# Rotary embedding from one Q/K projection with a half-partition swap on the vector engine, and a reordered first-half item schedule

A Trainium2 kernel in raw Bass, reviewed for correctness before it was run.

## The reference

~~~python
import numpy as np
import jax
import jax.numpy as jnp
def _softmax(x, axis=-1):
    return jax.nn.softmax(x, axis=axis)
def _gelu(x):
    return jax.nn.gelu(x, approximate=True)
def _silu(x):
    return jax.nn.silu(x)
def _sigmoid(x):
    return jax.nn.sigmoid(x)
def _layernorm(x, axis=-1, eps=1e-05):
    m = jnp.mean(x, axis=axis, keepdims=True)
    v = jnp.var(x, axis=axis, keepdims=True)
    return (x - m) / jnp.sqrt(v + eps)
def _scatter_add(tgt, idx, src, axis=0):
    return tgt.at[idx].add(src)
def _segment_sum(src, seg, n):
    return jax.ops.segment_sum(src, seg, n)
kernel_name = 'mk_sandwich_d1_jaxref_r4_a15259'
def setup_inputs(seed: int=0):
    np.random.seed(seed)
    _w = jnp.asarray
    def _L0_attn_setup():
        import jax, jax.numpy as jnp
        import numpy as np
        D_MODEL = 256
        NHEAD = 16
        HEAD_DIM = D_MODEL // NHEAD
        def _rope(x, sin, cos):
            half = x.shape[-1] // 2
            x1, x2 = (x[..., :half], x[..., half:])
            rotated = jnp.concatenate([-x2, x1], axis=-1)
            return x * cos + rotated * sin
        key = jax.random.key(seed)
        ks = jax.random.split(key, 9)
        s = 0.02
        x = jax.random.normal(ks[0], (2, 512, D_MODEL), dtype=jnp.float32)
        Wq = jax.random.normal(ks[1], (D_MODEL, D_MODEL), dtype=jnp.float32) * s
        bq = jnp.zeros((D_MODEL,), jnp.float32)
        Wk = jax.random.normal(ks[2], (D_MODEL, D_MODEL), dtype=jnp.float32) * s
        bk = jnp.zeros((D_MODEL,), jnp.float32)
        Wv = jax.random.normal(ks[3], (D_MODEL, D_MODEL), dtype=jnp.float32) * s
        bv = jnp.zeros((D_MODEL,), jnp.float32)
        Wo = jax.random.normal(ks[4], (D_MODEL, D_MODEL), dtype=jnp.float32) * s
        bo = jnp.zeros((D_MODEL,), jnp.float32)
        return {'x': x, 'Wq': Wq, 'bq': bq, 'Wk': Wk, 'bk': bk, 'Wv': Wv, 'bv': bv, 'Wo': Wo, 'bo': bo}
    _L0_attn_in = _L0_attn_setup()
    def _L0_ffn_setup():
        import jax, jax.numpy as jnp
        import numpy as np
        D_MODEL = 256
        H_SHARED = 512
        H_ROUTED = 256
        N_EXPERTS = 8
        TOP_K = 2
        key = jax.random.key(seed)
        ks = jax.random.split(key, 8)
        B, T = (2, 512)
        sc_d = 1.0 / np.sqrt(D_MODEL)
        sc_hs = 1.0 / np.sqrt(H_SHARED)
        sc_hr = 1.0 / np.sqrt(H_ROUTED)
        return {'x': jax.random.normal(ks[0], (B, T, D_MODEL), dtype=jnp.float32), 'router_w': jax.random.normal(ks[1], (N_EXPERTS, D_MODEL), dtype=jnp.float32) * sc_d, 'router_bias': jnp.zeros((N_EXPERTS,), dtype=jnp.float32), 'sw1': jax.random.normal(ks[2], (D_MODEL, H_SHARED), dtype=jnp.float32) * sc_d, 'sw3': jax.random.normal(ks[3], (D_MODEL, H_SHARED), dtype=jnp.float32) * sc_d, 'sw2': jax.random.normal(ks[4], (H_SHARED, D_MODEL), dtype=jnp.float32) * sc_hs, 'ew1': jax.random.normal(ks[5], (N_EXPERTS, D_MODEL, H_ROUTED), dtype=jnp.float32) * sc_d, 'ew2': jax.random.normal(ks[6], (N_EXPERTS, H_ROUTED, D_MODEL), dtype=jnp.float32) * sc_hr}
    _L0_ffn_in = _L0_ffn_setup()
    _d = {'L0_attn_x': _L0_attn_in['x'], 'L0_attn_Wq': _L0_attn_in['Wq'], 'L0_attn_bq': _L0_attn_in['bq'], 'L0_attn_Wk': _L0_attn_in['Wk'], 'L0_attn_bk': _L0_attn_in['bk'], 'L0_attn_Wv': _L0_attn_in['Wv'], 'L0_attn_bv': _L0_attn_in['bv'], 'L0_attn_Wo': _L0_attn_in['Wo'], 'L0_attn_bo': _L0_attn_in['bo'], 'L0_ffn_router_w': _L0_ffn_in['router_w'], 'L0_ffn_router_bias': _L0_ffn_in['router_bias'], 'L0_ffn_sw1': _L0_ffn_in['sw1'], 'L0_ffn_sw3': _L0_ffn_in['sw3'], 'L0_ffn_sw2': _L0_ffn_in['sw2'], 'L0_ffn_ew1': _L0_ffn_in['ew1'], 'L0_ffn_ew2': _L0_ffn_in['ew2']}
    _x0 = _d['L0_attn_x']
    _d['L0_attn_x'] = jax.random.normal(jax.random.fold_in(jax.random.key(seed), 1), (32, 512, 256), dtype=_x0.dtype)
    del _x0
    return _d
def reference(L0_attn_x, L0_attn_Wq, L0_attn_bq, L0_attn_Wk, L0_attn_bk, L0_attn_Wv, L0_attn_bv, L0_attn_Wo, L0_attn_bo, L0_ffn_router_w, L0_ffn_router_bias, L0_ffn_sw1, L0_ffn_sw3, L0_ffn_sw2, L0_ffn_ew1, L0_ffn_ew2):
    def _L0_attn_ref(x, Wq, bq, Wk, bk, Wv, bv, Wo, bo):
        import jax, jax.numpy as jnp
        import numpy as np
        D_MODEL = 256
        NHEAD = 16
        HEAD_DIM = D_MODEL // NHEAD
        def _rope(x, sin, cos):
            half = x.shape[-1] // 2
            x1, x2 = (x[..., :half], x[..., half:])
            rotated = jnp.concatenate([-x2, x1], axis=-1)
            return x * cos + rotated * sin
        B, L, D = x.shape
        H, Dh = (NHEAD, HEAD_DIM)
        q = (x @ Wq.T + bq).reshape(B, L, H, Dh)
        k = (x @ Wk.T + bk).reshape(B, L, H, Dh)
        v = (x @ Wv.T + bv).reshape(B, L, H, Dh)
        inv_freq = 1.0 / 10000.0 ** (jnp.arange(0, Dh, 2, dtype=jnp.float32) / Dh)
        t = jnp.arange(L, dtype=jnp.float32)
        freqs = jnp.einsum('i,j->ij', t, inv_freq)
        emb = jnp.concatenate([freqs, freqs], axis=-1)
        cos = jnp.cos(emb)[None, :, None, :]
        sin = jnp.sin(emb)[None, :, None, :]
        q = _rope(q, sin, cos)
        k = _rope(k, sin, cos)
        scores = jnp.einsum('bqhd,bkhd->bhqk', q, k) / jnp.sqrt(jnp.float32(Dh))
        attn = jax.nn.softmax(scores, axis=-1)
        out = jnp.einsum('bhqk,bkhd->bqhd', attn, v).reshape(B, L, D)
        return out @ Wo.T + bo
    def _L0_ffn_ref(x, router_w, router_bias, sw1, sw3, sw2, ew1, ew2):
        import jax, jax.numpy as jnp
        import numpy as np
        D_MODEL = 256
        H_SHARED = 512
        H_ROUTED = 256
        N_EXPERTS = 8
        TOP_K = 2
        B, T, C = x.shape
        xf = x.reshape(-1, C)
        shared_out = jax.nn.silu(xf @ sw1) * (xf @ sw3) @ sw2
        s = jax.nn.sigmoid((xf @ router_w.T).astype(jnp.float32))
        sel_scores = s + router_bias.astype(jnp.float32)
        _, topk_idx = jax.lax.top_k(sel_scores, TOP_K)
        s_sel = jnp.take_along_axis(s, topk_idx, axis=1)
        denom = s_sel.sum(axis=1, keepdims=True)
        gates = jnp.where(denom > 1e-09, s_sel / (denom + 1e-09), 1.0 / TOP_K).astype(x.dtype)
        one_hot = jax.nn.one_hot(topk_idx, N_EXPERTS, dtype=x.dtype)
        comb = jnp.einsum('nke,nk->ne', one_hot, gates)
        h = jax.nn.gelu(jnp.einsum('nd,edh->neh', xf, ew1), approximate=False)
        y = jnp.einsum('neh,ehd->ned', h, ew2)
        routed_out = jnp.einsum('ned,ne->nd', y, comb)
        return (shared_out + routed_out).reshape(B, T, C)
    x = L0_attn_x
    x = x + _layernorm(_L0_attn_ref(_layernorm(x, axis=-1), L0_attn_Wq, L0_attn_bq, L0_attn_Wk, L0_attn_bk, L0_attn_Wv, L0_attn_bv, L0_attn_Wo, L0_attn_bo), axis=-1)
    x = x + _layernorm(_L0_ffn_ref(_layernorm(x, axis=-1), L0_ffn_router_w, L0_ffn_router_bias, L0_ffn_sw1, L0_ffn_sw3, L0_ffn_sw2, L0_ffn_ew1, L0_ffn_ew2), axis=-1)
    return x
_drawn_inputs = setup_inputs
def setup_inputs(seed=0):
    import zlib
    import numpy as np
    out = dict(_drawn_inputs(seed))
    spreads = {'L0_attn_bq': (0.0, 0.7),
     'L0_attn_bk': (0.0, 0.8),
     'L0_attn_bv': (0.0, 0.1),
     'L0_attn_bo': (0.0, 0.1),
     'L0_ffn_router_bias': (0.0, 0.1)}
    factors = {'L0_attn_Wq': 3.175, 'L0_attn_Wk': 3.162}
    for name, (base, spread) in spreads.items():
        noise = np.random.default_rng([zlib.crc32(name.encode()), seed]).standard_normal(out[name].shape)
        drawn = base * np.exp(spread * noise) if base else spread * noise
        out[name] = jnp.asarray(drawn.astype(out[name].dtype))
    for name, factor in factors.items():
        out[name] = (out[name] * factor).astype(out[name].dtype)
    return out
~~~

## The kernel before

This version passed the check below.

Parts that the change does not touch are left out, as marked.

~~~python
import concourse.bass as bass
from concourse import mybir
from contextlib import ExitStack
F32 = mybir.dt.float32
F16 = mybir.dt.float16
U32 = mybir.dt.uint32
ACT = mybir.ActivationFunctionType
ALU = mybir.AluOpType
AX = mybir.AxisListType
NB, L, D = 32, 512, 256
H, DH = 16, 16
HS, HR, NE = 512, 256, 8
P = 128
NT = L // P
KT = D // P
MS = HS // P
MR = HR // P
EPS = 1e-5
WS = 64.0
SM = float(DH) ** -0.5
QK0 = 0
WV0 = QK0 + KT * 4 * D
WO0 = WV0 + KT * D
SA0 = WO0 + KT * D
SB0 = SA0 + KT * HS
SD0 = SB0 + KT * HS
EU0 = SD0 + MS * D
ED0 = EU0 + NE * KT * HR
RW0 = ED0 + NE * MR * D
WCOLS = RW0 + KT * NE
NCH = 8
CH = WCOLS // NCH
assert CH * NCH == WCOLS and CH <= 4 * L
NS = H * 2
NQ = 16
KR = 66
FIRST_HALF = (
    ["OT3", "V0", "V1", "DS0", "AT0", "AT1", "DS1", "D0", "WO0", "WO1", "LNO1", "D1", "D2", "LNO2", "D3", "LNC1",
     "D4", "D5", "LNC2", "D6", "XT0", "XT1"]
    + [f"D{n}" for n in range(7, 16)] + ["LNF1", "U0", "U1", "LNF2"] + [f"U{n}" for n in range(2, 16)]
    + [f"S{n}" for n in range(2 * MS)] + ["LNA1", "MT", "LNA2"]
)
BETWEEN = {1: ["XA0"], 2: ["XA1"], 3: ["RT"], 4: ["Q0"], 5: ["Q1", "GATE"], 6: ["OT0", "Q2"], 7: ["Q3"], 8: ["Q4"],
           9: ["Q5"], 10: ["OT1", "Q6"], 11: ["Q7"], 14: ["OT2"]}
SCORES_OVER = 42
def stage_of(item):
    if item[:2] in ("OT",):
        return "c" if item == "OT3" else "b"
    if item[0] == "V" or item == "MT":
        return "b"
    if item[0] == "D" or item[:3] == "LNF":
        return "d"
    if item[:2] == "XA" or item[0] == "Q" or item[:3] == "LNA":
        return "a"
    return "c"
SHIFT = {"a": 1, "b": 0, "c": -1, "d": -2}
USES_BANK = ("OT", "V", "DS", "AT", "D", "WO", "XT", "U", "S", "MT", "XA", "RT", "Q")
def uses_bank(item):
    return not item.startswith("LN") and item != "GATE"
def first_half():
    done = 0
    for n, item in enumerate(FIRST_HALF):
        upto = min(NS, (n + 1) * NS // SCORES_OVER)
        yield range(done, upto), item
        done = upto
class Step:
# ... lines 67 to 77 left out
    def count(self, stage, per, c):
        return self.i * per + (SHIFT[stage] * per + c)
    def first(self, stage):
        return self.at + SHIFT[stage] == 0
    def bank(self, item):
# ... lines 83 to 96 left out
LOOP = (2, NB - 2)
def walk(eng, body):
    every = steps()
    for s in every:
        if s.at < LOOP[0] or s.at > LOOP[1]:
            body(s)
        elif s.at == LOOP[0]:
            with eng.Fori(LOOP[0], LOOP[1] + 1) as i:
                body(Step(i, s.at, s.base, list(s.used)))
def block_program(nc, x, wall, bqk, rows, tabs, iota, ident, zeros, out):
    ctx = ExitStack()
    with ctx:
        def sb(name, shape, dt):
            return ctx.enter_context(nc.sbuf_tensor(name, shape, dt))
        def sem(name):
            return ctx.enter_context(nc.semaphore(name))
        w_hi = sb("w_hi", [P, WCOLS], F16)
        w_lo = sb("w_lo", [P, WCOLS], F16)
        ident32 = sb("ident32", [P, P], F32)
        ident16 = sb("ident16", [P, P], F16)
        bqk_sb = sb("bqk_sb", [P, 8], F32)
        rows_sb = sb("rows_sb", [P, 2 * D + NE], F32)
        tabs_sb = sb("tabs_sb", [P, 2, L], F32)
        iota_sb = sb("iota_sb", [P, NE], F32)
        minus_half = sb("minus_half", [P, NT], F32)
        bv_b, bo_b, rb_b = rows_sb[:, 0:D], rows_sb[:, D:2 * D], rows_sb[:, 2 * D:]
        xin = sb("xin", [P, NT, D], F32)
        xnT_h = sb("xnT_h", [P, KT, L], F16)
        xnT_l = sb("xnT_l", [P, KT, L], F16)
        rope = sb("rope", [P, 2, L], F32)
        hid = rope
        rot_h = sb("rot_h", [P, 2, 2, L], F16)
        rot_l = sb("rot_l", [P, 2, 2, L], F16)
        qS = sb("qS", [P, H, L], F16)
        kS = sb("kS", [P, H, L], F16)
        vaug = sb("vaug", [P, NT, H, 32], F32)
        negm = sb("negm", [P, NT, H], F32)
        mcols = sb("mcols", [P, NT, 2 * H], F16)
        mrows = sb("mrows", [2 * H, L], F16)
# ... lines 136 to 165 left out
        psum = ctx.enter_context(nc.psum_tensor("psum", [P, 8 * L], F32))
# ... lines 167 to 206 left out
        A_, O_, C_, F_ = range(4)
        REP = 9 * 16
        NLN = 2 * NT + 1
        GST = 25
        block = ctx.enter_context(nc.Block())
        @block.sync
        def _(sp):
# ... lines 214 to 226 left out
            def body(s):
                if s.has["a"]:
                    src = seq(x, s, "a")
                    if not s.first("a"):
                        sp.wait_ge(xT_hi, s.count("a", KT, 0))
                    sp.dma_start(xin[:, :, :], src).then_inc(x_loaded, 16)
                if s.has["d"]:
# ... lines 234 to 241 left out
                if s.has["b"]:
# ... lines 243 to 245 left out
                    sp.dma_start(x1[:, :, :], src).then_inc(xres_loaded, 16)
                    sp.wait_ge(emptied[s.bank("MT")], s.nth("MT"))
                    for r in range(2):
                        sp.dma_start(qS[64 + r:65 + r, :, :], mrows[H * r:H * (r + 1), :]).then_inc(m_loaded, 16)
                if s.has["a"]:
                    for half in range(2):
                        hs = slice(8 * half, 8 * half + 8)
                        if s.has["b"]:
                            sp.wait_ge(scoresT_full, s.count("b", 2 * NQ, NQ * (half + 1)))
                        sp.dma_start(qS[64:66, hs, :], zeros).then_inc(rep_done[half], 16)
                        sp.wait_ge(rope_lo, s.count("a", 4, 2 * half + 2))
                        for r in range(4):
                            sp.dma_start(qS[DH * r:DH * (r + 1), hs, :],
                                         (rot_h, rot_l, rot_h, rot_l)[r][:, 0, half, :]).then_inc(rep_done[half], 16)
                            sp.dma_start(kS[DH * r:DH * (r + 1), hs, :],
                                         (rot_h, rot_h, rot_l, rot_l)[r][:, 1, half, :]).then_inc(rep_done[half], 16)
            walk(sp, body)
            sp.wait_ge(stored, 16 * NB)
        @block.tensor
        def _(pe):
# ... lines 266 to 274 left out
            def claim(s, item):
                if s.refills(item):
                    pe.wait_ge(emptied[s.bank(item)], s.nth(item) - 1)
                return bank(s.bank(item)), filled[s.bank(item)]
            def features(s, item, w0, width, kts, xh, xl):
                dst, sig = claim(s, item)
                three(dst, [(w_hi[:, w0 + kt * width:w0 + kt * width + P], w_lo[:, w0 + kt * width:w0 + kt * width + P],
                             xh[:, kt, :], xl[:, kt, :]) for kt in range(kts)]).then_inc(sig, 1)
            def tokens(s, item, tp, w0, kts, xh, xl, k0=0):
                dst, sig = claim(s, item)
                for u in range(2):
                    t = 2 * tp + u
                    last = three(dst[:, u * D:(u + 1) * D],
                                 [(xh[:, k0 + k, t * P:(t + 1) * P], xl[:, k0 + k, t * P:(t + 1) * P],
                                   w_hi[:, w0 + k * D:w0 + (k + 1) * D], w_lo[:, w0 + k * D:w0 + (k + 1) * D])
                                  for k in range(kts)])
                last.then_inc(sig, 1)
            def turned(s, item, src):
                dst, sig = claim(s, item)
                for t in range(NT):
                    last = nc.tensor.transpose(dst[:, t * P:(t + 1) * P], src(t), ident32[:, :])
                last.then_inc(sig, 1)
            def scores(s, n):
                h = n // 2
                if n % 16 == 0:
                    pe.wait_ge(rep_done[n // 16], s.count("b", REP, REP))
                if n >= 2:
                    pe.wait_ge(scores_max, s.count("b", NS, n - 1))
                elif not s.first("b"):
                    pe.wait_ge(exp_done, s.count("b", NS, n - 1))
                for u in range(2):
                    q0 = (2 * (n % 2) + u) * P
                    last = mm(pair(n)[:, u * L:(u + 1) * L], qS[0:KR, h, q0:q0 + P], kS[0:KR, h, :],
                              start=True, stop=True)
                last.then_inc(scores_full, 1)
            def scoresT(s, n, p):
                g, kt = n // 4, n % 4
# ... lines 312 to 318 left out
                for u in range(2):
                    h = 4 * g + 2 * p + u
                    last = mm(pair(m)[:, u * L:(u + 1) * L], kS[0:KR, h, kt * P:(kt + 1) * P], qS[0:KR, h, :],
                              start=True, stop=True)
                last.then_inc(scoresT_full, 1)
            def weighted(s, n):
                g, kt = n // 4, n % 4
                if n == 0:
                    pe.wait_ge(emptied[s.bank("V1")], s.nth("V1"))
                if kt == 0 and not (g == 0 and s.first("b")):
                    pe.wait_ge(oT_ready, s.count("b", 4, g))
                pe.wait_ge(exp_done, s.count("b", NS, 2 * n + 2))
                for j in range(4):
                    last = mm(pv[32 * j:32 * j + 32, :], vaug[:, kt, 4 * g + j, :], probs[:, n % 2, j, :],
                              start=(kt == 0), stop=(kt == 3))
                last.then_inc(pv_done, 1)
            def item_pe(s, item):
                if item[:2] == "OT":
# ... lines 337 to 339 left out
                elif item[:2] == "AT":
                    kt = int(item[2:])
                    pe.wait_ge(emptied[s.bank("OT3")], s.nth("OT3"))
                    turned(s, item, lambda t: tok[:, t, kt * P:(kt + 1) * P])
                elif item[:2] == "XT":
# ... lines 345 to 353 left out
                elif item[:2] == "WO":
                    for kt in range(KT):
                        pe.wait_ge(emptied[s.bank(f"AT{kt}")], s.nth(f"AT{kt}"))
                    tokens(s, item, int(item[2:]), WO0, KT, cT_h, cT_l)
                elif item[:2] == "DS":
                    pe.wait_ge(h_lo, s.count("d", NE * MR + MS, NE * MR + MS))
                    tokens(s, item, int(item[2:]), SD0, MS, sh_h, sh_l)
                elif item[0] == "D":
                    e, tp = divmod(int(item[1:]), 2)
                    tokens(s, item, tp, ED0 + e * MR * D, MR, eh_h, eh_l, MR * e)
                elif item[0] == "U":
                    e, m = divmod(int(item[1:]), MR)
                    if item == "U0":
                        for kt in range(KT):
                            pe.wait_ge(emptied[s.bank(f"XT{kt}")], s.nth(f"XT{kt}"))
                    features(s, item, EU0 + e * KT * HR + m * P, HR, KT, cT_h, cT_l)
                elif item[0] == "S":
                    m, ab = divmod(int(item[1:]), 2)
                    features(s, item, (SA0, SB0)[ab] + m * P, HS, KT, cT_h, cT_l)
                elif item[0] == "Q":
                    n = int(item[1:])
                    half, w, ab = n // 4, n // 2 % 2, n % 2
                    if n == 0:
                        for kt in range(KT):
                            pe.wait_ge(emptied[s.bank(f"XA{kt}")], s.nth(f"XA{kt}"))
                    features(s, item, QK0 + (2 * w + ab) * D + half * P, 4 * D, KT, xnT_h, xnT_l)
                elif item == "RT":
                    dst, sig = claim(s, item)
                    for t in range(NT):
                        ts = slice(t * P, (t + 1) * P)
                        k = 0
                        for kt in range(KT):
                            rw = slice(RW0 + kt * NE, RW0 + (kt + 1) * NE)
                            for a, b in ((cT_h, w_hi), (cT_h, w_lo), (cT_l, w_hi), (cT_l, w_lo)):
                                last = mm(dst[:, t * NE:(t + 1) * NE], a[:, kt, ts], b[:, rw],
                                          start=(k == 0), stop=(k == 4 * KT - 1))
                                k += 1
                    last.then_inc(sig, 1)
                elif item == "MT":
                    dst, sig = claim(s, item)
                    pe.wait_ge(m_split, s.count("b", 2, 2))
                    half = dst[:, 0:L // 2].bitcast(F16)
                    for t in range(NT):
                        last = nc.tensor.transpose(half[0:2 * H, t * P:(t + 1) * P], mcols[:, t, :], ident16[:, :])
                    last.then_inc(sig, 1)
            pe.wait_ge(c_made, 2)
            pe.wait_ge(p_made, 3)
            pe.wait_ge(w_lo_made, NCH)
            def body(s):
                for tiles, item in first_half():
# ... lines 404 to 421 left out
        def _(act):
            A = nc.scalar.activation
            def item_act(s, item):
                if item[:2] in ("AT", "XT", "XA"):
                    kt = int(item[2:])
                    act.wait_ge(filled[s.bank(item)], s.nth(item))
                    src = bank(s.bank(item))
                    if item[:2] == "XA":
                        if s.has["b"]:
                            act.wait_ge(emptied[s.bank("V1")], s.nth("V1"))
                        A(xnT_h[:, kt, :], src, ACT.Identity).then_inc(xT_hi, 1)
                    else:
                        if item[:2] == "XT":
                            act.wait_ge(emptied[s.bank("WO1")], s.nth("WO1"))
                        A(cT_h[:, kt, :], src, ACT.Identity).then_inc(cT_hi, 1)
                elif item[:2] == "DS":
                    tp = int(item[2:])
                    act.wait_ge(filled[s.bank(item)], s.nth(item))
                    src = bank(s.bank(item))
                    if not s.first("d"):
                        act.wait_ge(stored, s.count("d", 16, 0))
                    A(y[:, 2 * tp:2 * tp + 2, :].rearrange("p a b -> p (a b)"), src, ACT.Identity,
                      scale=1.0 / WS).then_inc(emptied[s.bank(item)], 1)
                elif item[0] == "U":
                    n = int(item[1:])
                    act.wait_ge(filled[s.bank(item)], s.nth(item))
                    src = bank(s.bank(item))
                    if n >= 2 or not s.first("c"):
                        act.wait_ge(h_lo, s.count("c", NE * MR + MS, n - 1))
                    if n == 0:
                        act.wait_ge(rope_lo, s.count("b", 4, 4) if s.has["b"] else 4 * NB)
                    A(hid[:, n % 2, :], src, ACT.Gelu, scale=1.0 / WS)
                    A(eh_h[:, n, :], src, ACT.Gelu, scale=1.0 / WS).then_inc(emptied[s.bank(item)], 1)
                elif item[0] == "S":
                    m, ab = divmod(int(item[1:]), 2)
                    if ab == 0:
                        act.wait_ge(filled[s.bank(item)], s.nth(item))
                        src = bank(s.bank(item))
                        act.wait_ge(h_lo, s.count("c", NE * MR + MS, NE * MR + m - 1))
                        A(hid[:, m % 2, :], src, ACT.Silu, scale=1.0 / WS).then_inc(emptied[s.bank(item)], 1)
                    else:
                        act.wait_ge(emptied[s.bank(item)], s.nth(item))
                        A(sh_h[:, m, :], hid[:, m % 2, :], ACT.Identity).then_inc(sh_hi, 1)
                elif item[0] == "Q" and int(item[1:]) % 2:
                    n = int(item[1:]) // 2
                    half, w = divmod(n, 2)
                    act.wait_ge(rope_sum, s.count("a", 4, n + 1))
                    if n == 0 and not s.first("a"):
                        for r in range(2):
                            act.wait_ge(rep_done[r], s.count("a", REP, 0))
                    A(rot_h[:, w, half, :], rope[:, 0, :], ACT.Identity).then_inc(rope_hi, 1)
                elif item == "RT":
                    act.wait_ge(filled[s.bank(item)], s.nth(item))
                    src = bank(s.bank(item))
                    if not s.first("c"):
                        act.wait_ge(gate_step, s.count("c", GST, 0))
                    A(gexp[:, :, :].rearrange("p a b -> p (a b)"), src[:, 0:NT * NE], ACT.Exp,
                      scale=-1.0 / WS).then_inc(emptied[s.bank(item)], 1)
            def exps(s, n, p):
                m = 2 * n + p
                act.wait_ge(scoresT_full, s.count("b", NS, m + 1))
                if p == 0 and (n >= 2 or not s.first("b")):
                    act.wait_ge(pv_done, s.count("b", NQ, n - 1))
                A(probs[:, n % 2, 2 * p:2 * p + 2, :].rearrange("p a b -> p (a b)"), pair(m), ACT.Exp,
                  scale=SM).then_inc(exp_done, 1)
            def group_out(s, g):
                act.wait_ge(pv_done, s.count("b", NQ, 4 * g + 4))
                if g >= 2:
                    act.wait_ge(emptied[s.bank(f"OT{g - 2}")], s.nth(f"OT{g - 2}"))
                elif g == 1 and s.has["c"]:
                    act.wait_ge(emptied[s.bank("OT3")], s.nth("OT3"))
                A(oT[:, g % 2, :], pv, ACT.Identity).then_inc(oT_ready, 1)
            for c in range(NCH):
                act.wait_ge(w_loaded[c % 2], 16 * (c // 2 + 1))
                A(w_hi[:, c * CH:(c + 1) * CH], probs[:, c % 2, :, :].rearrange("p a b -> p (a b)")[:, 0:CH],
                  ACT.Identity, scale=WS).then_inc(w_hi_made, 1)
            def body(s):
                for _, item in first_half():
# ... lines 500 to 514 left out
        def _(pool):
            TT = nc.gpsimd.tensor_tensor
            nc.gpsimd.memset(vaug[:, :, :, :], 1.0).then_inc(p_made, 1)
            pool.wait_ge(p_made, 1)
            nc.gpsimd.memset(kS[64:66, :, :], 1.0).then_inc(p_made, 1)
            pool.wait_ge(p_made, 2)
            nc.gpsimd.memset(minus_half[:, :], -0.5).then_inc(p_made, 1)
            pool.wait_ge(p_made, 3)
            def item_pool(s, item):
                if item[:2] == "LN" and item[3] == "1":
                    k = "AOCF".index(item[2])
                    pool.wait_ge(ln_step[k], s.count(stage_of(item), NLN, NLN))
                    TT(rstd[:, k, :], veps[:, k, :], minus_half[:, :], ALU.pow).then_inc(rstd_ready[k], 1)
                elif item[0] == "U":
                    n = int(item[1:])
                    pool.wait_ge(emptied[s.bank(item)], s.nth(item))
                    TT(eh_l[:, n, :], hid[:, n % 2, :], eh_h[:, n, :], ALU.subtract).then_inc(h_lo, 1)
                elif item[0] == "S" and int(item[1:]) % 2:
                    m = int(item[1:]) // 2
                    pool.wait_ge(sh_hi, s.count("c", MS, m + 1))
                    TT(sh_l[:, m, :], hid[:, m % 2, :], sh_h[:, m, :], ALU.subtract).then_inc(h_lo, 1)
                elif item[0] == "Q" and int(item[1:]) % 2:
                    n = int(item[1:]) // 2
                    half, w = divmod(n, 2)
                    pool.wait_ge(emptied[s.bank(f"Q{2 * n}")], s.nth(f"Q{2 * n}"))
                    pool.wait_ge(emptied[s.bank(item)], s.nth(item))
                    TT(rope[:, 0, :], rope[:, 0, :], rope[:, 1, :], ALU.add).then_inc(rope_sum, 1)
                    pool.wait_ge(rope_hi, s.count("a", 4, n + 1))
                    TT(rot_l[:, w, half, :], rope[:, 0, :], rot_h[:, w, half, :], ALU.subtract).then_inc(rope_lo, 1)
            def body(s):
                for _, item in first_half():
                    if s.has[stage_of(item)]:
                        item_pool(s, item)
                for n in range(NQ):
                    for item in BETWEEN.get(n, []):
                        if s.has[stage_of(item)]:
                            item_pool(s, item)
            walk(pool, body)
        @block.vector
        def _(dve):
            V = nc.vector
            def norm_stats(s, k, src):
                st = "acc d".replace(" ", "")[k]
                c = lambda n: s.count(st, NLN, n)
                for t in range(NT):
                    V.bn_stats(st6[:, k, t, :], src[:, t, :]).then_inc(ln_step[k], 1)
                dve.wait_ge(ln_step[k], c(NT))
# ... lines 562 to 564 left out
                dve.wait_ge(ln_step[k], c(2 * NT))
                V.tensor_scalar(veps[:, k, :], mv[:, k, :, 1], EPS, None, ALU.add).then_inc(ln_step[k], 1)
            def norm_apply(s, k, dst, src):
                st = "accd"[k]
                dve.wait_ge(rstd_ready[k], s.count(st, 1, 1))
                for t in range(NT):
                    V.tensor_scalar(dst[:, t, :], src[:, t, :], mv[:, k, t, 0:1], rstd[:, k, t:t + 1],
                                    ALU.subtract, ALU.mult).then_inc(applied[k], 1)
            def gates(s):
                k = [0]
# ... lines 575 to 582 left out
                V.tensor_tensor(gsel[:, :, :], gs[:, :, :], rb_b.unsqueeze(1).broadcast_to([P, NT, NE]),
                                ALU.add).then_inc(gate_step, 1)
                dve.wait_ge(gate_step, s.count("c", GST, k[0]))
                V.memset(carry[:, 4:5], 0.0)
# ... lines 587 to 609 left out
                for c, (a, b) in enumerate(((gss, 3), (gmask, 2))):
                    k[0] += 1
                    V.tensor_tensor(gtmp[:, c, :, :], a[:, :, :],
                                    gden[:, b, :].unsqueeze(2).broadcast_to([P, NT, NE]), ALU.mult).then_inc(gate_step, 1)
                dve.wait_ge(gate_step, s.count("c", GST, k[0]))
                step(V.tensor_tensor(comb[:, :, :], gtmp[:, 0, :, :], gtmp[:, 1, :, :], ALU.add))
                assert k[0] == GST, k[0]
            def item_dve(s, item):
                if uses_bank(item):
                    done = emptied[s.bank(item)]
                if item[:2] == "OT":
# ... lines 621 to 623 left out
                    if item == "OT0" and s.has["c"]:
                        dve.wait_ge(emptied[s.bank("XT1")], s.nth("XT1"))
                    stage = stage_of(item)
                    v = src.rearrange("p (a c) -> p a c", c=32)
                    V.reciprocal(recip[:, g, :], v[:, :, DH]).then_inc(recip_ready, 1)
                    dve.wait_ge(recip_ready, s.count(stage, 4, g + 1))
                    V.tensor_tensor(tok[:, :, 64 * g:64 * g + 64].rearrange("p t (j c) -> p t j c", c=DH),
                                    src.rearrange("p (t j c) -> p t j c", t=NT, c=32)[:, :, :, 0:DH],
                                    recip[:, g, :].rearrange("p (t j) -> p t j", t=NT).unsqueeze(3)
                                    .broadcast_to([P, NT, 4, DH]), ALU.mult).then_inc(done, 1)
                elif item[:2] in ("AT", "XT", "XA"):
                    kt = int(item[2:])
                    dve.wait_ge(filled[s.bank(item)], s.nth(item))
                    src = bank(s.bank(item))
                    if item[:2] == "XA":
                        dve.wait_ge(xT_hi, s.count("a", KT, kt + 1))
                        V.tensor_tensor(xnT_l[:, kt, :], src, xnT_h[:, kt, :], ALU.subtract).then_inc(done, 1)
                    else:
                        dve.wait_ge(cT_hi, s.count("c", 2 * KT, kt + 1 + (KT if item[:2] == "XT" else 0)))
                        V.tensor_tensor(cT_l[:, kt, :], src, cT_h[:, kt, :], ALU.subtract).then_inc(done, 1)
                elif item[0] == "V":
                    tp = int(item[1:])
# ... lines 646 to 649 left out
                    for u in range(2):
                        last = V.scalar_tensor_tensor(vaug[:, 2 * tp + u, :, 0:DH],
                                                      src[:, u * D:(u + 1) * D].rearrange("p (h c) -> p h c", c=DH),
                                                      1.0 / WS, bv_b.rearrange("p (h c) -> p h c", c=DH),
                                                      ALU.mult, ALU.add)
                    last.then_inc(done, 1)
                elif item[:2] == "WO":
                    tp = int(item[2:])
                    dve.wait_ge(filled[s.bank(item)], s.nth(item))
                    src = bank(s.bank(item))
                    for u in range(2):
                        last = V.scalar_tensor_tensor(tok[:, 2 * tp + u, :], src[:, u * D:(u + 1) * D], 1.0 / WS, bo_b,
                                                      ALU.mult, ALU.add)
                    last.then_inc(done, 1)
                elif item == "LNO1":
                    for tp in range(2):
                        dve.wait_ge(emptied[s.bank(f"WO{tp}")], s.nth(f"WO{tp}"))
                    norm_stats(s, O_, tok)
                elif item == "LNO2":
# ... lines 669 to 671 left out
                    for t in range(NT):
                        V.tensor_tensor(x1[:, t, :], x1[:, t, :], tok[:, t, :], ALU.add).then_inc(x1_ready, 1)
                elif item == "LNC1":
                    dve.wait_ge(x1_ready, s.count("c", NT, NT))
# ... lines 676 to 680 left out
                elif item[0] == "D":
# ... lines 682 to 685 left out
                    so_far = f"D{n - 2}" if n >= 2 else f"DS{tp}"
                    dve.wait_ge(emptied[s.bank(so_far)], s.nth(so_far))
                    for u in range(2):
                        t = 2 * tp + u
                        last = V.scalar_tensor_tensor(y[:, t, :], src[:, u * D:(u + 1) * D], comb[:, t, e:e + 1],
                                                      y[:, t, :], ALU.mult, ALU.add)
                    last.then_inc(done, 1)
                elif item == "LNF1":
                    for n in (14, 15):
                        dve.wait_ge(emptied[s.bank(f"D{n}")], s.nth(f"D{n}"))
                    norm_stats(s, F_, y)
                elif item == "LNF2":
                    norm_apply(s, F_, y, y)
                    dve.wait_ge(applied[F_], s.count("d", NT, NT))
                    dve.wait_ge(x1_kept, s.count("d", 16, 16))
                    for t in range(NT):
                        V.tensor_tensor(y[:, t, :], y[:, t, :], x1old[:, t, :], ALU.add).then_inc(y_ready, 1)
                elif item == "LNA1":
                    dve.wait_ge(x_loaded, s.count("a", 16, 16))
                    norm_stats(s, A_, xin)
                elif item == "LNA2":
                    norm_apply(s, A_, xin, xin)
                elif item[0] == "S" and int(item[1:]) % 2:
                    m = int(item[1:]) // 2
                    dve.wait_ge(filled[s.bank(item)], s.nth(item))
                    src = bank(s.bank(item))
                    dve.wait_ge(emptied[s.bank(f"S{2 * m}")], s.nth(f"S{2 * m}"))
                    V.scalar_tensor_tensor(hid[:, m % 2, :], hid[:, m % 2, :], 1.0 / WS, src, ALU.mult,
                                           ALU.mult).then_inc(done, 1)
                elif item[0] == "Q":
                    n = int(item[1:])
                    half, w, ab = n // 4, n // 2 % 2, n % 2
                    dve.wait_ge(filled[s.bank(item)], s.nth(item))
                    src = bank(s.bank(item))
                    if ab == 0 and (n > 0 or not s.first("a")):
                        dve.wait_ge(rope_lo, s.count("a", 4, n // 2))
                    if n == 0 and s.has["c"]:
                        dve.wait_ge(h_lo, s.count("c", NE * MR + MS, NE * MR + MS))
                    b = (w * 2 + ab) * 2 + half
                    V.scalar_tensor_tensor(rope[:, ab, :], src, bqk_sb[:, b:b + 1], tabs_sb[:, ab, :], ALU.add,
                                           ALU.mult).then_inc(done, 1)
                elif item == "GATE":
                    dve.wait_ge(emptied[s.bank("RT")], s.nth("RT"))
                    gates(s)
                elif item == "MT":
                    dve.wait_ge(scores_max, s.count("b", NS, NS))
                    V.tensor_copy(mcols[:, :, 0:H], negm[:, :, :]).then_inc(m_split, 1)
                    dve.wait_ge(m_split, s.count("b", 2, 1))
                    V.tensor_tensor(mcols[:, :, H:2 * H], negm[:, :, :], mcols[:, :, 0:H],
                                    ALU.subtract).then_inc(m_split, 1)
                    dve.wait_ge(filled[s.bank(item)], s.nth(item))
                    src = bank(s.bank(item))
                    if not s.first("b"):
                        dve.wait_ge(m_loaded, s.count("b", 32, 0))
                    V.tensor_copy(mrows[:, :], src[:, 0:L // 2].bitcast(F16)[0:2 * H, :]).then_inc(done, 1)
            def maxima(s, n):
                h, qp = divmod(n, 2)
                dve.wait_ge(scores_full, s.count("b", NS, n + 1))
                if n == 0 and not s.first("b"):
                    dve.wait_ge(m_split, s.count("b", 2, 0))
                V.tensor_reduce(negm[:, 2 * qp:2 * qp + 2, h], pair(n).rearrange("p (a b) -> p a b", b=L), axis=AX.X,
                                op=ALU.max, negate=True).then_inc(scores_max, 1)
            dve.wait_ge(c_loaded, 16 * 5)
            V.tensor_copy(ident16[:, :], ident32[:, :]).then_inc(c_made, 1)
            V.tensor_scalar(bqk_sb[:, :], bqk_sb[:, :], WS, None, ALU.mult).then_inc(c_made, 1)
            dve.wait_ge(c_made, 2)
            dve.wait_ge(p_made, 3)
            for c in range(NCH):
                dve.wait_ge(w_hi_made, c + 1)
                cols = slice(c * CH, (c + 1) * CH)
                V.scalar_tensor_tensor(w_lo[:, cols], probs[:, c % 2, :, :].rearrange("p a b -> p (a b)")[:, 0:CH],
                                       WS, w_hi[:, cols], ALU.mult, ALU.subtract).then_inc(w_lo_made, 1)
            def body(s):
                for tiles, item in first_half():
                    if s.has["b"]:
                        for n in tiles:
                            maxima(s, n)
                    if s.has[stage_of(item)]:
                        item_dve(s, item)
                for n in range(NQ):
                    for item in BETWEEN.get(n, []):
                        if s.has[stage_of(item)]:
                            item_dve(s, item)
            walk(dve, body)
_PARAMS = ["x", "wall", "bqk", "rows", "tabs", "iota", "ident", "zeros"]
def kernel(L0_attn_x, L0_attn_Wq, L0_attn_bq, L0_attn_Wk, L0_attn_bk, L0_attn_Wv, L0_attn_bv, L0_attn_Wo, L0_attn_bo,
           L0_ffn_router_w, L0_ffn_router_bias, L0_ffn_sw1, L0_ffn_sw3, L0_ffn_sw2, L0_ffn_ew1, L0_ffn_ew2):
    import numpy as np
    import concourse.bacc as bacc
    from concourse import mybir as mb
    from concourse.bass_utils import run_bass_kernel_spmd
    a = np.asarray
    order = np.array([[[(8 * hf + hh) * DH + j for hh in range(8)] for j in range(DH)] for hf in range(2)]).ravel()
    swapped = np.array([f // DH * DH + (f % DH + DH // 2) % DH for f in order])
    def rows_on_partitions(w):
        return w.reshape(-1, P, w.shape[-1]).transpose(1, 0, 2).reshape(P, -1)
    qT, kT = a(L0_attn_Wq).T, a(L0_attn_Wk).T
    wqk = np.concatenate([qT[:, order], qT[:, swapped], kT[:, order], kT[:, swapped]], axis=1)
    parts = [wqk, a(L0_attn_Wv).T, a(L0_attn_Wo).T, a(L0_ffn_sw1), a(L0_ffn_sw3), a(L0_ffn_sw2)]
    parts += [a(L0_ffn_ew1)[e] for e in range(NE)] + [a(L0_ffn_ew2)[e] for e in range(NE)] + [a(L0_ffn_router_w).T]
    wall = np.concatenate([rows_on_partitions(w) for w in parts], axis=1)
    bq, bk = a(L0_attn_bq), a(L0_attn_bk)
    bqk = np.stack([b[o].reshape(2, P)[hf] for b in (bq, bk) for o in (order, swapped) for hf in range(2)], axis=1)
    rows = np.concatenate([np.broadcast_to(a(r)[None, :], (P, a(r).shape[0]))
                           for r in (L0_attn_bv, L0_attn_bo, L0_ffn_router_bias)], axis=1)
    inv = (np.float32(1.0) / np.power(np.float32(10000.0), np.arange(0, DH, 2, dtype=np.float32) / np.float32(DH)))
    pos = np.array([NT * p + t for t in range(NT) for p in range(P)], np.float32)
    ang = (pos[None, :] * inv[:, None].astype(np.float32)).astype(np.float64)
    j = np.arange(P) // 8
    sign = np.where(j < DH // 2, -1.0, 1.0)[:, None]
    tabs = np.concatenate([np.cos(ang)[j % 8] / WS, sign * np.sin(ang)[j % 8] / WS], axis=1).astype(np.float32)
    iota = np.broadcast_to(np.arange(NE, dtype=np.float32)[None, :], (P, NE))
    ident = np.eye(P, dtype=np.float32)
    zeros = np.zeros((2, 8 * L), np.float16)
    arrays = dict(x=a(L0_attn_x), wall=wall, bqk=bqk, rows=rows, tabs=tabs, iota=iota, ident=ident, zeros=zeros)
    arrays = {k: np.ascontiguousarray(v) for k, v in arrays.items()}
    nc = bacc.Bacc("TRN2", target_bir_lowering=False, num_devices=1)
    args = [nc.dram_tensor(f"{k}_dram", arrays[k].shape, mb.dt.from_np(arrays[k].dtype), kind="ExternalInput").ap()
            for k in _PARAMS]
    args.append(nc.dram_tensor("out_dram", (NB, L, D), mb.dt.float32, kind="ExternalOutput").ap())
    block_program(nc, *args)
    r = run_bass_kernel_spmd(nc, [{f"{k}_dram": v for k, v in arrays.items()}], core_ids=[0])
    return r.results[0]["out_dram"]
~~~

## The change

The previous version projected every query and key feature twice, once plainly and once with the two halves of each head swapped, so that the rotary sum was a partition-aligned add. The feature order already puts a feature's rotary partner 64 partitions away. This version therefore projects once and lets the vector engine read the projection from one 64-partition half and write the sine product to the other. That removes four of eight projection items per sequence and 1024 weight columns, and moves the sum and the fp16 high/low split from GpSimd and ScalarE to VectorE. The input layernorm and the row-maximum transpose also move up among the `U` items, so that their latency is hidden before the second half.

~~~diff
--- before.py
+++ after.py
@@ -18,31 +18,31 @@
 EPS = 1e-5
 WS = 64.0
 SM = float(DH) ** -0.5
 QK0 = 0
-WV0 = QK0 + KT * 4 * D
+WV0 = QK0 + KT * 2 * D
 WO0 = WV0 + KT * D
 SA0 = WO0 + KT * D
 SB0 = SA0 + KT * HS
 SD0 = SB0 + KT * HS
 EU0 = SD0 + MS * D
 ED0 = EU0 + NE * KT * HR
 RW0 = ED0 + NE * MR * D
 WCOLS = RW0 + KT * NE
-NCH = 8
+NCH = 7
 CH = WCOLS // NCH
 assert CH * NCH == WCOLS and CH <= 4 * L
 NS = H * 2
 NQ = 16
 KR = 66
 FIRST_HALF = (
     ["OT3", "V0", "V1", "DS0", "AT0", "AT1", "DS1", "D0", "WO0", "WO1", "LNO1", "D1", "D2", "LNO2", "D3", "LNC1",
      "D4", "D5", "LNC2", "D6", "XT0", "XT1"]
-    + [f"D{n}" for n in range(7, 16)] + ["LNF1", "U0", "U1", "LNF2"] + [f"U{n}" for n in range(2, 16)]
-    + [f"S{n}" for n in range(2 * MS)] + ["LNA1", "MT", "LNA2"]
+    + [f"D{n}" for n in range(7, 16)] + ["LNF1", "U0", "U1", "LNF2"] + [f"U{n}" for n in range(2, 12)]
+    + ["LNA1", "U12", "MT", "U13", "LNA2", "U14", "U15"] + [f"S{n}" for n in range(2 * MS)]
 )
-BETWEEN = {1: ["XA0"], 2: ["XA1"], 3: ["RT"], 4: ["Q0"], 5: ["Q1", "GATE"], 6: ["OT0", "Q2"], 7: ["Q3"], 8: ["Q4"],
-           9: ["Q5"], 10: ["OT1", "Q6"], 11: ["Q7"], 14: ["OT2"]}
+BETWEEN = {1: ["XA0"], 2: ["XA1"], 3: ["RT"], 4: ["Q0"], 5: ["GATE"], 6: ["OT0"], 7: ["Q1"], 9: ["Q2"],
+           10: ["OT1"], 12: ["Q3"], 14: ["OT2"]}
 SCORES_OVER = 42
 def stage_of(item):
     if item[:2] in ("OT",):
         return "c" if item == "OT3" else "b"
@@ -113,9 +113,9 @@
         w_hi = sb("w_hi", [P, WCOLS], F16)
         w_lo = sb("w_lo", [P, WCOLS], F16)
         ident32 = sb("ident32", [P, P], F32)
         ident16 = sb("ident16", [P, P], F16)
-        bqk_sb = sb("bqk_sb", [P, 8], F32)
+        bqk_sb = sb("bqk_sb", [P, 4], F32)
         rows_sb = sb("rows_sb", [P, 2 * D + NE], F32)
         tabs_sb = sb("tabs_sb", [P, 2, L], F32)
         iota_sb = sb("iota_sb", [P, NE], F32)
         minus_half = sb("minus_half", [P, NT], F32)
@@ -371,13 +371,13 @@
                     m, ab = divmod(int(item[1:]), 2)
                     features(s, item, (SA0, SB0)[ab] + m * P, HS, KT, cT_h, cT_l)
                 elif item[0] == "Q":
                     n = int(item[1:])
-                    half, w, ab = n // 4, n // 2 % 2, n % 2
+                    half, w = divmod(n, 2)
                     if n == 0:
                         for kt in range(KT):
                             pe.wait_ge(emptied[s.bank(f"XA{kt}")], s.nth(f"XA{kt}"))
-                    features(s, item, QK0 + (2 * w + ab) * D + half * P, 4 * D, KT, xnT_h, xnT_l)
+                    features(s, item, QK0 + w * D + half * P, 2 * D, KT, xnT_h, xnT_l)
                 elif item == "RT":
                     dst, sig = claim(s, item)
                     for t in range(NT):
                         ts = slice(t * P, (t + 1) * P)
@@ -461,16 +461,8 @@
                         A(hid[:, m % 2, :], src, ACT.Silu, scale=1.0 / WS).then_inc(emptied[s.bank(item)], 1)
                     else:
                         act.wait_ge(emptied[s.bank(item)], s.nth(item))
                         A(sh_h[:, m, :], hid[:, m % 2, :], ACT.Identity).then_inc(sh_hi, 1)
-                elif item[0] == "Q" and int(item[1:]) % 2:
-                    n = int(item[1:]) // 2
-                    half, w = divmod(n, 2)
-                    act.wait_ge(rope_sum, s.count("a", 4, n + 1))
-                    if n == 0 and not s.first("a"):
-                        for r in range(2):
-                            act.wait_ge(rep_done[r], s.count("a", REP, 0))
-                    A(rot_h[:, w, half, :], rope[:, 0, :], ACT.Identity).then_inc(rope_hi, 1)
                 elif item == "RT":
                     act.wait_ge(filled[s.bank(item)], s.nth(item))
                     src = bank(s.bank(item))
                     if not s.first("c"):
@@ -532,16 +524,8 @@
                 elif item[0] == "S" and int(item[1:]) % 2:
                     m = int(item[1:]) // 2
                     pool.wait_ge(sh_hi, s.count("c", MS, m + 1))
                     TT(sh_l[:, m, :], hid[:, m % 2, :], sh_h[:, m, :], ALU.subtract).then_inc(h_lo, 1)
-                elif item[0] == "Q" and int(item[1:]) % 2:
-                    n = int(item[1:]) // 2
-                    half, w = divmod(n, 2)
-                    pool.wait_ge(emptied[s.bank(f"Q{2 * n}")], s.nth(f"Q{2 * n}"))
-                    pool.wait_ge(emptied[s.bank(item)], s.nth(item))
-                    TT(rope[:, 0, :], rope[:, 0, :], rope[:, 1, :], ALU.add).then_inc(rope_sum, 1)
-                    pool.wait_ge(rope_hi, s.count("a", 4, n + 1))
-                    TT(rot_l[:, w, half, :], rope[:, 0, :], rot_h[:, w, half, :], ALU.subtract).then_inc(rope_lo, 1)
             def body(s):
                 for _, item in first_half():
                     if s.has[stage_of(item)]:
                         item_pool(s, item)
@@ -713,18 +697,32 @@
                     V.scalar_tensor_tensor(hid[:, m % 2, :], hid[:, m % 2, :], 1.0 / WS, src, ALU.mult,
                                            ALU.mult).then_inc(done, 1)
                 elif item[0] == "Q":
                     n = int(item[1:])
-                    half, w, ab = n // 4, n // 2 % 2, n % 2
+                    half, w = divmod(n, 2)
                     dve.wait_ge(filled[s.bank(item)], s.nth(item))
                     src = bank(s.bank(item))
-                    if ab == 0 and (n > 0 or not s.first("a")):
-                        dve.wait_ge(rope_lo, s.count("a", 4, n // 2))
                     if n == 0 and s.has["c"]:
                         dve.wait_ge(h_lo, s.count("c", NE * MR + MS, NE * MR + MS))
-                    b = (w * 2 + ab) * 2 + half
-                    V.scalar_tensor_tensor(rope[:, ab, :], src, bqk_sb[:, b:b + 1], tabs_sb[:, ab, :], ALU.add,
-                                           ALU.mult).then_inc(done, 1)
+                    if n > 0 or not s.first("a"):
+                        dve.wait_ge(rope_lo, s.count("a", 4, n))
+                    b = slice(2 * w + half, 2 * w + half + 1)
+                    V.scalar_tensor_tensor(rope[:, 0, :], src, bqk_sb[:, b], tabs_sb[:, 0, :], ALU.add, ALU.mult)
+                    for to, of in ((0, P // 2), (P // 2, 0)):
+                        last = V.scalar_tensor_tensor(rope[to:to + P // 2, 1, :], src[of:of + P // 2, :],
+                                                      bqk_sb[of:of + P // 2, b], tabs_sb[of:of + P // 2, 1, :],
+                                                      ALU.add, ALU.mult)
+                    last.then_inc(done, 1)
+                    dve.wait_ge(emptied[s.bank(item)], s.nth(item))
+                    V.tensor_tensor(rope[:, 0, :], rope[:, 0, :], rope[:, 1, :], ALU.add).then_inc(rope_sum, 1)
+                    dve.wait_ge(rope_sum, s.count("a", 4, n + 1))
+                    if n == 0 and not s.first("a"):
+                        for r in range(2):
+                            dve.wait_ge(rep_done[r], s.count("a", REP, 0))
+                    V.tensor_copy(rot_h[:, w, half, :], rope[:, 0, :]).then_inc(rope_hi, 1)
+                    dve.wait_ge(rope_hi, s.count("a", 4, n + 1))
+                    V.tensor_tensor(rot_l[:, w, half, :], rope[:, 0, :], rot_h[:, w, half, :],
+                                    ALU.subtract).then_inc(rope_lo, 1)
                 elif item == "GATE":
                     dve.wait_ge(emptied[s.bank("RT")], s.nth("RT"))
                     gates(s)
                 elif item == "MT":
@@ -775,25 +773,24 @@
     from concourse import mybir as mb
     from concourse.bass_utils import run_bass_kernel_spmd
     a = np.asarray
     order = np.array([[[(8 * hf + hh) * DH + j for hh in range(8)] for j in range(DH)] for hf in range(2)]).ravel()
-    swapped = np.array([f // DH * DH + (f % DH + DH // 2) % DH for f in order])
     def rows_on_partitions(w):
         return w.reshape(-1, P, w.shape[-1]).transpose(1, 0, 2).reshape(P, -1)
     qT, kT = a(L0_attn_Wq).T, a(L0_attn_Wk).T
-    wqk = np.concatenate([qT[:, order], qT[:, swapped], kT[:, order], kT[:, swapped]], axis=1)
+    wqk = np.concatenate([qT[:, order], kT[:, order]], axis=1)
     parts = [wqk, a(L0_attn_Wv).T, a(L0_attn_Wo).T, a(L0_ffn_sw1), a(L0_ffn_sw3), a(L0_ffn_sw2)]
     parts += [a(L0_ffn_ew1)[e] for e in range(NE)] + [a(L0_ffn_ew2)[e] for e in range(NE)] + [a(L0_ffn_router_w).T]
     wall = np.concatenate([rows_on_partitions(w) for w in parts], axis=1)
     bq, bk = a(L0_attn_bq), a(L0_attn_bk)
-    bqk = np.stack([b[o].reshape(2, P)[hf] for b in (bq, bk) for o in (order, swapped) for hf in range(2)], axis=1)
+    bqk = np.stack([b[order].reshape(2, P)[hf] for b in (bq, bk) for hf in range(2)], axis=1)
     rows = np.concatenate([np.broadcast_to(a(r)[None, :], (P, a(r).shape[0]))
                            for r in (L0_attn_bv, L0_attn_bo, L0_ffn_router_bias)], axis=1)
     inv = (np.float32(1.0) / np.power(np.float32(10000.0), np.arange(0, DH, 2, dtype=np.float32) / np.float32(DH)))
     pos = np.array([NT * p + t for t in range(NT) for p in range(P)], np.float32)
     ang = (pos[None, :] * inv[:, None].astype(np.float32)).astype(np.float64)
     j = np.arange(P) // 8
-    sign = np.where(j < DH // 2, -1.0, 1.0)[:, None]
+    sign = np.where(j < DH // 2, 1.0, -1.0)[:, None]
     tabs = np.concatenate([np.cos(ang)[j % 8] / WS, sign * np.sin(ang)[j % 8] / WS], axis=1).astype(np.float32)
     iota = np.broadcast_to(np.arange(NE, dtype=np.float32)[None, :], (P, NE))
     ident = np.eye(P, dtype=np.float32)
     zeros = np.zeros((2, 8 * L), np.float16)
~~~

## The check

The check is the build for the chip, then a run in the instruction-level simulator with its race detector on. The run must end, and the outputs must be finite and agree with the reference within bounds. The ways it can end:

A. it passes
B. a data race: two accesses to the same memory (SBUF, PSUM or DRAM) that nothing orders, a PSUM bank conflict among them
C. a semaphore race: a wait that different increments can meet, or an increment or clear that is not ordered with a wait and can change what the wait sees
D. deadlock or hang: instructions wait on each other for ever, whether the build finds the cycle, the simulator stops, or the run times out
E. NaN or inf turns up in an output or on the way
F. wrong values: finite, but they differ from the reference by more than the check allows
G. a read of memory that was never written or still holds another tile's data, or an access out of bounds
H. the build refuses the kernel: no space, an operand or instruction that the hardware rules do not allow, or a check of the builder such as low-precision accumulation
I. the chip stops the program with an error

## The review, before the run

**Layout and numerics.** Partition p holds feature j = p//8, so the partner (j+8)%16 sits at p±64.
- Outputs 0..63 read `src[64:128]` with `tabs_sb[64:128, 1]`. The new `sign` is -1 for j ≥ 8, which gives -x2·sin.
- Outputs 64..127 read the lower half with +1, which gives x1·sin. Both match the reference.
- The bias slice follows the source half. Column `2 * w + half` matches the stacking of `bqk` (q0, q1, k0, k1).
- Weights: each kt block is 512 columns, and `QK0 + w * D + half * P` with width `2 * D` addresses it. WCOLS is 14352 - 1024 = 13328 = 7·1904, and 1904 ≤ 2048.

**Operand legality.** In the half-swap op both SBUF inputs (`tabs_sb[of:...]` and the pointer scalar `bqk_sb[of:...]`) start on the same partition. The third input is PSUM. The Trainium skill's VectorE page puts the equal-start rule, and the chip hang, on SBUF inputs; its model treats the output's start quadrant separately. Only the output is shifted, between 0 and 64. This looks legal, but nothing else visible in the kernel does it.

**rope/hid.** The two names are one buffer.
- Q0 waits for all 24 `h_lo` of stage c, so the last GpSimd reads of `hid` are done. ScalarE's reads precede those through `sh_hi`.
- Each later Q waits `rope_lo >= 4i+n`, so the previous split has read `rope`.
- U0 waits for all four `rope_lo` of the sequence before writing `hid`.
- Within a Q, the three products are covered by `last.then_inc(done, 1)` and the wait on `emptied`. This is the same signal-on-last pattern as `WO` into `LNO1`.
- The sum, the fp16 copy and the subtraction are separated by `rope_sum` and `rope_hi` waits.

**rot_h/rot_l.** At n == 0 the vector engine waits for both `rep_done` at `REP*i`, so the earlier copies have been read. Those DMAs were issued in the previous step, so there is no cycle. This step's `scores` already waited for them, so the next zeros DMA cannot stand in for them. SP waits `rope_lo` for 2 and then 4; n = 0,1 are q,k of half 0 and n = 2,3 those of half 1.

**Counts.** `rope_sum`, `rope_hi` and `rope_lo` each rise by four per sequence, all from VectorE. Each Q raises `emptied` once.

**Schedule.** FIRST_HALF still has 60 entries. All 32 score tiles are issued by index 41; `MT` is at 47, so its `scores_max` wait can be met.
- GpSimd's `LNA1` follows U11, and U13 on ScalarE needs only U0..U11 in `h_lo`.
- U14 needs GpSimd's U12, which follows the `LNA1` statistics; those need only `x_loaded`, SP's first transfer of the body.
- PE's `MT` needs `m_split` and an earlier bank release. No cycle appears.
- S0 needs 15 `h_lo`, which still frees `hid[:,0]` after U14.
- In the second half every engine walks the same `BETWEEN` list, and `OT0` to `OT2` keep their positions.

**Removed waits.** ScalarE and GpSimd no longer wait inside the Q items. Their later writes stay ordered: `cT_h` after `RT` through `filled` of `AT0`, `eh_l` after the `D` matmuls through `filled`/`emptied` of U, and `xnT_h` through `emptied` of V1.

**Least trust.** Bank users per full step fall from 66 to 62. Score pairs seem to take four banks and `pv` one, which leaves three. 66 divides by three and 62 does not. If `Step.bank` restarts its rotation each step and `nth` uses per-bank counts (21, 21, 20), all is well. If `base` carries the rotation across the `Fori` trips, the epilogue's counts would be wrong and a wait could never be met. `bank`, `nth` and `steps` are not shown. Passing `used` as a list suggests per-bank accounting. Reuse two items apart at the step boundary is harmless, because each release depends only on earlier items.

A 77%, B 4%, C 2%, D 7%, E 1%, F 3%, G 1%, H 4%, I 1%.
Forecast: A.

## The result

The version passed the check.

## Which parts matter

Each of these was run through the same check:

- the change without its part at lines 22 to 31 (from `WV0 = QK0 + KT * 4 * D`) of the kernel before: was refused by the build ("IndexError: slice (Some(12558), Some(14352), None) for dimension 1 is out of range [0, 13328] for [128, 13328] /   line 803, in kernel: block_program(nc, *args) /   line 212, in block_program: @block.sync")
- the change without its part at lines 465 to 543 (from `elif item[0] == "Q" and int(item[1:]) % 2:`) of the kernel before: failed with a data race ("RaceCondition: Single-core race (core 0) / WRITE(rot_h) without proper synchronization with prior op WRITE(rot_h) which is DVE instruction #30, but this WRITE is only synchronized with DVE instructions through #29. / Prior Instruction I-5384 : DVE TensorCopy wait:S[rope_sum]>=1 out=[dt.float16@rot_h_set:[[2048, 128], [1, 512]]] in=[dt.float32@rope_set:[[1024, 128], [1, 512]]]  update:S[rope_hi]++1")
- the change without its part at lines 717 to 779 (from `half, w, ab = n // 4, n // 2 % 2, n % 2`) of the kernel before: was refused by the build ("IndexError: slice (Some(4), Some(5), None) for dimension 1 is out of range [0, 4] for [128, 4] /   line 753, in _: walk(dve, body) /   line 102, in walk: body(s)")

## Why

**One layout, one set of constants.** The change removes 1024 weight columns, so `WV0 = QK0 + KT * 2 * D` must move with the host's two-part `wqk`. `NCH = 7` fits the new width: 13328 = 7 × 1904, and 1904 ≤ 2048; 8 chunks of 1666 would divide it too (not run). The run without this part kept 14352 columns in 8 chunks of 1794; its last chunk, 12558 to 14352, ran past the 13328 columns of `wall`, and the build refused it.

The bias array shrank in the same way. With the old handler, `b = (w * 2 + ab) * 2 + half` gives 0, 2, 4 for Q0, Q1, Q2, and column 4 is outside `[P, 4]`. The run without the new handler was refused at exactly that slice.

**One writer of `rot_h`.** VectorE now makes the sum, the fp16 high part and the low part itself. With the old handlers on ScalarE and GpSimd left in, the detector reported a second `WRITE(rot_h)` unordered with the VectorE `TensorCopy` that waits on `rope_sum>=1`. The message does not name the second writer; the ScalarE line `A(rot_h[:, w, half, :], rope[:, 0, :], ACT.Identity)`, which waits for the same count, fits it.

**Order within a Q.** The three products are closed by `last.then_inc(done, 1)` and the wait on `emptied`. The sum, copy and subtraction are separated by waits on `rope_sum` and `rope_hi`. The next Q waits `rope_lo` at `s.count("a", 4, n)` before it overwrites `rope`. Dropping one of these would leave a same-engine read after write or write after read unordered (not run).

**Reuse across sequences.** `hid` is `rope`. Q0 waits for all 20 `h_lo` of stage c (16 from `U`, 4 from `S`), and U0 waits for the four `rope_lo` of the sequence in stage b, one ahead of its own, whose rotary work ran in the second half of the step before. `rot_h` is rewritten only after both `rep_done` reach `REP` times the earlier sequences. The zeros DMA of this step cannot stand in for an earlier copy, because `scores` waits for the same count and zeros waits for `scoresT_full`.

**Sign and halves.** Partition p holds feature p // 8, so the rotary partner is 64 partitions away. The sine row and the bias are now sliced at the source half `of`, so `sign` had to flip with them. Keeping the old sign would negate the rotated term: finite wrong values (not run).

**Moved `MT`.** All 32 score tiles are issued by list index 41, and `MT` stands at 47. On VectorE `MT` waits for `scores_max` at `NS`, which VectorE itself raises in `maxima`. Placed before index 41 it would wait for its own later instructions (not run). The same wait means that SP puts the row maxima into `qS` rows 64 and 65 only after every `scores` matmul of that sequence has read them.

**Not settled.** Bank users per full step fall from 66 to 62. The pass shows that the `emptied` and `filled` counts come out under this number, but `Step.bank`, `nth` and `steps` are left out, so the reason is not shown. The reordered list, the sign and the operand halves were not run apart. No timing was shown.

## On a chip

No chip run is shown. The new half-swap writes at partition 0 from inputs at 64 and the reverse; its two SBUF inputs share a start partition, which is what the Trainium skill's "VectorE: DVE Perf Modes" page requires of this kind of instruction, and in that page's hold-and-hang model an output in another quadrant can hold an instruction but is no part of what makes it hang. That a signal on the last of several VectorE instructions covers the earlier ones rests on the code's pattern and on the skill's statement that this queue is strictly in order.

## The review in hindsight

The forecast was right. The deciding steps were the column arithmetic, the wait-by-wait trace of `rope`, `hid`, `rot_h` and `rot_l`, and the index count that put `MT` at 47, behind the last score tile. The runs with parts left out bear out the first of these and that the old ScalarE and GpSimd handlers had to go.

One number was wrong: "Q0 waits for all 24 `h_lo` of stage c". `NE * MR + MS` is 8 · 2 + 4 = 20. The conclusion stands, because the code uses the expression and the 16 `U` and 4 `S` increments meet it.

The place named as least trusted, the bank rotation with 62 users, hung on lines that are left out. Leaving part of the chance on a hang there was fair.

## What to carry to other kernels

When a computation moves from one engine to another, delete the old engine's handler in the same change: the run that kept it had two unordered writers of one buffer. When a packed array shrinks, recompute every offset, chunk count and column index built on it; two of the runs were refused at a slice past the new end. When work is split by partition halves, check that the SBUF inputs, pointer scalar included, of each `scalar_tensor_tensor` or `tensor_tensor` start on the same partition; by the skill's VectorE page the compiler back end refuses these instructions when they differ.
